# A change to a kernel

A Trainium2 kernel in raw Bass. Each change is traced through the code before it is run; then its result is given, and at the end why.

## The inputs

From the reference program:

~~~python
kernel_name = 'mk_gnn_resnorm_d2_gnn_r8_b2e21c'
~~~

The reference program's inputs, by name, type and shape:

~~~text
x: float32 [12500, 128]
src: int32 [212500]
dst: int32 [212500]
edge_type_8: int32 [212500]
edge_weight: float32 [212500]
L0_gnn_W_msg: float32 [128, 128]
L0_gnn_b_msg: float32 [128]
L0_gnn_W_out: float32 [128, 128]
L0_gnn_b_out: float32 [128]
L1_gnn_w1: float32 [8, 128, 128]
L1_gnn_sl1: float32 [128, 128]
L1_gnn_b1: float32 [128]
L1_gnn_w2: float32 [8, 128, 128]
L1_gnn_sl2: float32 [128, 128]
L1_gnn_b2: float32 [128]
~~~

## The kernel

This version passes the check below.

~~~python
from contextlib import ExitStack
import concourse.bass as bass
from concourse import mybir
P = 128
F32 = mybir.dt.float32
I32 = mybir.dt.int32
ALU = mybir.AluOpType
ACT = mybir.ActivationFunctionType
AX = mybir.AxisListType.X
UNROLL = 4
TPG = 8
HALF = TPG // 2
GROUP = TPG * P
ROWS = 104
NO_NODE = float(1 << 20)
LN_EPS = 1e-5
class Block:
    def __init__(self, b, first, u):
        self.b = b
        self.n = b + first
        self.u = u % UNROLL
class At:
    def __init__(self, s, u):
        self.s = s
        self.u = u
        self.static = isinstance(s, int)
    def block(self, behind, count, first=0):
        if self.static and not 0 <= self.s + self.u - behind < count:
            return None
        return Block(self.s + (self.u - behind), first, self.u - behind)
    def group(self, q, per_step, count, first=0):
        g = self.s * per_step + (self.u * per_step + q)
        if self.static and not 0 <= g < count:
            return None
        return Block(g, first, self.u * per_step + q)
def pipeline(eng, emit, steps, full):
    lo = -(-(full[0] + UNROLL) // UNROLL)
    hi = max(full[1] // UNROLL, lo)
    for s in range(lo * UNROLL):
        emit(At(s - s % UNROLL, s % UNROLL))
    if hi > lo:
        with eng.Fori(lo, hi) as i:
            for u in range(UNROLL):
                emit(At(i * UNROLL, u))
    for s in range(hi * UNROLL, steps):
        emit(At(s - s % UNROLL, s % UNROLL))
def need(eng, sem, value):
    if isinstance(value, int) and value <= 0:
        return
    eng.wait_ge(sem, value)
def build(nc, x, src, dst, edge_type, edge_weight, W_msg, b_msg, W_out, b_out,
          w1, sl1, b1, w2, sl2, b2, out):
    N, D = x.shape
    E = src.shape[0]
    R = w1.shape[0]
    assert D == P
    BLOCKS = -(-N // P)
    NP = BLOCKS * P
    TAIL = N - (BLOCKS - 1) * P
    GROUPS = -(-(-(-E // GROUP)) // UNROLL) * UNROLL
    EXTRA = -(-BLOCKS // UNROLL) * UNROLL
    SLOTS = -(-(GROUPS + EXTRA) // ROWS) * ROWS
    CHUNKS = SLOTS // ROWS
    assert GROUPS == 2 * ROWS and UNROLL % 2 == 0
    LAG = -(-(GROUPS // 2 * P - N) // P) + 1
    RD = R * D
    H = RD // 2
    ctx = ExitStack()
    with ctx:
        def sb(name, shape, dt=F32):
            return ctx.enter_context(nc.sbuf_tensor(name, shape, dt))
        def sem(name):
            return ctx.enter_context(nc.semaphore(name))
        def ring_sems(name, n):
            return [sem(f"{name}{i}") for i in range(n)]
        msg_table = nc.dram_tensor("msg_table", (N, D), F32, kind="Internal").ap()
        rel_tables = [nc.dram_tensor(f"rel_table{i}", (NP * R, D), F32, kind="Internal").ap()
                      for i in range(2)]
        x1_dram = nc.dram_tensor("x1_dram", (NP, D), F32, kind="Internal").ap()
        agg = sb("agg", [P, NP + P])
        msg_index = sb("msg_index", [P, SLOTS, TPG], I32)
        rel_index = sb("rel_index", [P, SLOTS, TPG], I32)
        place = sb("place", [P, SLOTS, TPG])
        weight = sb("weight", [P, SLOTS, TPG])
        base_row = sb("base_row", [1, SLOTS], I32)
        unfit_sb = sb("unfit_sb", [1, 1], I32)
        ident = sb("ident", [P, P])
        columns = sb("columns", [P, P])
        ones = sb("ones", [P, P])
        eps = sb("eps", [P, 1])
        wm = sb("wm", [P, D])
        wo = sb("wo", [P, D])
        bo = sb("bo", [1, D])
        bm = sb("bm", [P, D])
        wr = [sb(f"wr{i}", [P, RD]) for i in range(2)]
        ws = [sb(f"ws{i}", [P, D]) for i in range(2)]
        br = [sb(f"br{i}", [P, 1]) for i in range(2)]
        index = sb("index", [P, UNROLL, TPG], I32)
        rows = sb("rows", [P, UNROLL, TPG, D])
        onehot = sb("onehot", [P, 2, TPG, P])
        xin = sb("xin", [P, UNROLL, D])
        sums = sb("sums", [P, 2, P])
        y = sb("y", [P, 2, D])
        stats = sb("stats", [P, 2, 6])
        mv = sb("mv", [P, 2, 2])
        std = sb("std", [P, 2, 1])
        rstd = sb("rstd", [P, 2, 1])
        normed = sb("normed", [P, UNROLL, D])
        feat = sb("feat", [P, 2, P])
        tab = sb("tab", [P, UNROLL, RD])
        raws = [[sb(f"raw{c}_{a}", [P, GROUP], F32 if a == "weight" else I32)
                 for a in ("src", "dst", "type", "weight")] for c in range(2)]
        raw = raws[0]
        flt = [sb(f"flt_{a}", [P, GROUP]) for a in ("src", "rel", "place")]
        low = sb("low", [ROWS, CHUNKS])
        beyond = sb("beyond", [ROWS, 2])
        least = sb("least", [ROWS, 2])
        early = sb("early", [ROWS, 2])
        before = sb("before", [P, P])
        quads = rows[0:ROWS, :, :, :].rearrange("p u t (n f) -> p (u t n) f", f=4)
        sorted_dram = nc.dram_tensor("sorted_edges", (SLOTS * GROUP, 4), F32,
                                     kind="Internal").ap()
        member = sb("member", [P, BLOCKS])
        fill = sb("fill", [P, BLOCKS])
        fill_int = sb("fill_int", [P, BLOCKS], I32)
        rank = sb("rank", [P, BLOCKS])
        slot = sb("slot", [P, 1], I32)
        slot_f = sb("slot_f", [P, 1])
        quad = sb("quad", [P, 4])
        bank = [ctx.enter_context(nc.psum_tensor(f"bank{i}", [P, 512], F32)) for i in range(8)]
        ps_tab = [bank[0], bank[1]]
        ps_edge = [bank[2], bank[3]]
        ps_a = [bank[4], bank[5]]
        ps_t = [bank[6], bank[7]]
        s_const = sem("s_const")
        s_w = sem("s_w")
        s_raw = [ring_sems(f"s_raw{c}", 4) for c in range(2)]
        class LayoutSems:
            def __init__(self, name):
                self.clear = sem(f"{name}_clear")
                self.dve = sem(f"{name}_dve")
                self.flt = sem(f"{name}_flt")
                self.tr = sem(f"{name}_tr")
                self.te = sem(f"{name}_te")
                self.low = sem(f"{name}_low")
                self.cnt = sem(f"{name}_cnt")
                self.flag = sem(f"{name}_flag")
        lay, lay2 = LayoutSems("lay"), LayoutSems("lay2")
        s_quads = sem("s_quads")
        s_part = sem("s_part")
        s_partuse = sem("s_partuse")
        s_blank = sem("s_blank")
        s_blanked = sem("s_blanked")
        s_link = sem("s_link")
        s_member = sem("s_member")
        s_ranked = sem("s_ranked")
        s_quad = sem("s_quad")
        s_dealt = sem("s_dealt")
        s_start = sem("s_start")
        class NodeSems:
            def __init__(self, name, ln=False, table=False):
                if ln or not table or name == "msg":
                    self.xin = ring_sems(f"{name}_xin", UNROLL)
                    self.xuse = sem(f"{name}_xuse")
                if ln:
                    self.sums = sem(f"{name}_sums")
                    self.a = sem(f"{name}_a")
                    self.bn = sem(f"{name}_bn")
                    self.mv = sem(f"{name}_mv")
                    self.std = sem(f"{name}_std")
                    self.rstd = sem(f"{name}_rstd")
                    self.norm = sem(f"{name}_norm")
                    self.nst = ring_sems(f"{name}_nst", UNROLL)
                if table:
                    self.t = sem(f"{name}_t")
                    self.feat = sem(f"{name}_feat")
                    self.prod = sem(f"{name}_prod")
                    self.tabd = sem(f"{name}_tabd")
                    self.taba = sem(f"{name}_taba")
                    self.agg = sem(f"{name}_agg")
                    self.tst = ring_sems(f"{name}_tst", UNROLL)
        msg_sems = NodeSems("msg", table=True)
        node_sems = [NodeSems("n0", ln=True, table=True), NodeSems("n1", table=True),
                     NodeSems("n2", ln=True)]
        s_cut = sem("s_cut")
        s_pool_turn = sem("s_pool_turn")
        s_dve_turn = sem("s_dve_turn")
        s_zero = sem("s_zero")
        class EdgeSems:
            def __init__(self, name):
                self.index = sem(f"{name}_index")
                self.rows = [ring_sems(f"{name}_rows{k}", 2) for k in range(UNROLL)]
                self.hot = sem(f"{name}_hot")
                self.scaled = sem(f"{name}_scaled")
                self.relu = sem(f"{name}_relu")
                self.prod = sem(f"{name}_prod")
                self.added = sem(f"{name}_added")
        edge_main, edge_extra = EdgeSems("e"), EdgeSems("x")
        block = ctx.enter_context(nc.Block())
        IN_ORDER = 2
        LOADS = [1, 3]
        BATCHES = 8
        def load_edges(eng, c):
            if c:
                eng.wait_ge(lay.clear, 1)
            for k, a in enumerate((src, dst, edge_type, edge_weight)):
                left = min(E - c * ROWS * GROUP, ROWS * GROUP)
                full, part = divmod(left, GROUP)
                at, done = c * ROWS * GROUP, 0
                for m in ([full] if full == ROWS else [full // 16 * 16, full % 16]):
                    eng.dma_start(raws[c][k][done:done + m, :],
                                  a[at:at + m * GROUP].rearrange("(p n) -> p n", p=m)
                                  ).then_inc(s_raw[c][k], 16)
                    at, done = at + m * GROUP, done + m
                if part:
                    eng.dma_start(raws[c][k][done:done + 1, 0:part],
                                  a[at:at + part].rearrange("(p n) -> p n", p=1)
                                  ).then_inc(s_raw[c][k], 16)
        def load_sorted(eng):
            for c in range(CHUNKS):
                need(eng, lay2.tr, BATCHES * c)
                eng.dma_start(quads, sorted_dram[c * ROWS * GROUP:(c + 1) * ROWS * GROUP, :]
                              .rearrange("(p n) f -> p n f", p=ROWS)).then_inc(s_quads, 16)
        def dve_layout(sems, chunks, sorted_edges):
            link = [0]
            def linked(ins):
                ins.then_inc(sems.dve, 1)
                link[0] += 1
                nc.vector.wait_ge(sems.dve, link[0])
            if not sorted_edges:
                for k, empty in enumerate((0, int(NO_NODE), 0, 0)):
                    ins = nc.vector.memset(raws[1][k][96:ROWS, :], empty)
                ins.then_inc(sems.clear, 1)
            f_src, f_rel, f_place = (a[0:ROWS, :] for a in flt)
            for c in range(chunks):
                need(nc.vector, sems.tr, BATCHES * c)
                if sorted_edges:
                    e_src, e_dst, e_type = (quads[:, :, f] for f in range(3))
                    nc.vector.wait_ge(s_quads, 16 * (c + 1))
                else:
                    e_src, e_dst, e_type = (raws[c][f][0:ROWS, :] for f in range(3))
                    for k in range(3):
                        nc.vector.wait_ge(s_raw[c][k], 16 * LOADS[c])
                linked(nc.vector.tensor_reduce(out=low[:, c:c + 1], in_=e_dst, axis=AX,
                                               op=ALU.min))
                linked(nc.vector.tensor_scalar(low[:, c:c + 1], low[:, c:c + 1], float(N), None,
                                               ALU.min))
                linked(nc.vector.tensor_scalar(f_place, e_dst, low[:, c:c + 1], None,
                                               ALU.subtract))
                if not sorted_edges:
                    linked(nc.vector.tensor_scalar(f_src, f_place, float(P), None, ALU.is_ge))
                    linked(nc.vector.tensor_reduce(out=beyond[:, c:c + 1], in_=f_src, axis=AX,
                                                   op=ALU.add))
                    linked(nc.vector.tensor_tensor(out=early[:, c:c + 1], in0=low[:, c:c + 1],
                                                   in1=least[:, c:c + 1], op=ALU.is_lt))
                nc.vector.tensor_copy(f_src, e_src)
                nc.vector.scalar_tensor_tensor(out=f_rel, in0=e_src, scalar=float(R), in1=e_type,
                                               op0=ALU.mult, op1=ALU.add).then_inc(sems.flt, 1)
            nc.vector.wait_ge(sems.low, 1)
            ins = nc.vector.tensor_copy(base_row[0:1, 0:chunks * ROWS],
                                        bank[0][0:1, 0:chunks * ROWS])
            if not sorted_edges:
                nc.vector.wait_ge(sems.cnt, 1)
                ins = nc.vector.tensor_scalar(unfit_sb[0:1, 0:1], bank[1][0:1, 0:1],
                                              float(E - GROUPS * GROUP), None, ALU.add)
            ins.then_inc(sems.flag, 1)
        def pe_layout(sems, chunks, sorted_edges):
            batch = 0
            for c in range(chunks):
                e_weight = quads[:, :, 3] if sorted_edges else raws[c][3][0:ROWS, :]
                nc.tensor.wait_ge(sems.flt, c + 1)
                if not sorted_edges:
                    nc.tensor.wait_ge(s_raw[c][3], 16 * LOADS[c])
                for a in (flt[0][0:ROWS, :], flt[1][0:ROWS, :], flt[2][0:ROWS, :], e_weight):
                    for h in range(2):
                        need(nc.tensor, sems.te, batch - 7)
                        for j in range(HALF):
                            t = h * HALF + j
                            ins = nc.tensor.transpose(bank[batch % 8][:, j * ROWS:(j + 1) * ROWS],
                                                      a[:, t * P:(t + 1) * P],
                                                      ident[0:ROWS, 0:ROWS])
                        ins.then_inc(sems.tr, 1)
                        batch += 1
            need(nc.tensor, sems.te, batch)
            for c in range(chunks):
                ins = nc.tensor.matmul(bank[0][0:1, c * ROWS:(c + 1) * ROWS], low[:, c:c + 1],
                                       ident[0:ROWS, 0:ROWS], start=True, stop=True)
            ins.then_inc(sems.low, 1)
            if not sorted_edges:
                faults = [a[:, c:c + 1] for a in (beyond, early) for c in range(chunks)]
                for i, a in enumerate(faults):
                    ins = nc.tensor.matmul(bank[1][0:1, 0:1], a, ones[0:ROWS, 0:1], start=i == 0,
                                           stop=i == len(faults) - 1)
                ins.then_inc(sems.cnt, 1)
            nc.tensor.wait_ge(sems.flag, 1)
        def act_layout(sems, chunks):
            batch = 0
            for c in range(chunks):
                for a in (msg_index, rel_index, place, weight):
                    for h in range(2):
                        nc.scalar.wait_ge(sems.tr, batch + 1)
                        nc.scalar.activation(
                            a[:, c * ROWS:(c + 1) * ROWS, h * HALF:(h + 1) * HALF],
                            bank[batch % 8][:, 0:HALF * ROWS].rearrange("p (j g) -> p g j",
                                                                        j=HALF),
                            ACT.Copy).then_inc(sems.te, 1)
                        batch += 1
            nc.scalar.wait_ge(sems.te, batch)
        EP = max(d for d in range(1, P + 1) if E % d == 0)
        TILES = E // EP
        PARTS = -(-TILES // GROUP)
        while TILES % PARTS:
            PARTS += 1
        PT = TILES // PARTS
        def sync_sort(eng):
            eng.wait_ge(s_blank, 1)
            for c in range(CHUNKS):
                eng.dma_start(sorted_dram[c * ROWS * GROUP:(c + 1) * ROWS * GROUP, :]
                              .rearrange("(p n) f -> p n f", p=ROWS), quads
                              ).then_inc(s_blanked, 16)
            for n in range(2 * PARTS):
                need(eng, s_partuse, n)
                for k, a in enumerate((src, dst, edge_type, edge_weight)):
                    a = a.rearrange("(p t) -> p t", p=EP)
                    at = (n % PARTS) * PT
                    eng.dma_start(raw[k][0:EP, 0:PT], a[:, at:at + PT]).then_inc(s_part, 16)
            eng.wait_ge(s_dealt, 16 * TILES)
            load_sorted(eng)
            eng.wait_ge(lay2.tr, BATCHES * CHUNKS)
            eng.wait_ge(s_quads, 16 * CHUNKS)
        def dve_sort():
            v = nc.vector
            links = [0]
            def linked(ins):
                ins.then_inc(s_link, 1)
                links[0] += 1
                v.wait_ge(s_link, links[0])
            v.wait_ge(lay.te, BATCHES * IN_ORDER)
            linked(v.memset(quads, 0.0))
            v.memset(quads[:, :, 1:2], NO_NODE).then_inc(s_blank, 1)
            linked(v.memset(fill[:, :], 0.0))
            for n in range(2 * PARTS):
                deal = n >= PARTS
                v.wait_ge(s_part, 4 * 16 * (n + 1))
                for k in range(3):
                    ins = v.tensor_copy(flt[k][0:EP, 0:PT], raw[k][0:EP, 0:PT])
                linked(ins)
                linked(v.tensor_scalar(raw[0][0:EP, 0:PT], raw[1][0:EP, 0:PT], P.bit_length() - 1,
                                       None, ALU.logical_shift_right))
                if n == PARTS:
                    linked(v.tensor_scalar(fill[:, :], fill[:, :], float(GROUP - 1), None,
                                           ALU.add))
                    linked(v.tensor_copy(fill_int[:, :], fill[:, :]))
                    shift = GROUP.bit_length() - 1
                    linked(v.tensor_scalar(fill_int[:, :], fill_int[:, :], shift, shift,
                                           ALU.logical_shift_right, ALU.logical_shift_left))
                    linked(v.tensor_copy(fill[:, :], fill_int[:, :]))
                    v.sem_inc(s_start, 1)
                    v.wait_ge(s_start, 2)
                    linked(v.tensor_copy(sums[0:BLOCKS, 0, :], bank[2][0:BLOCKS, 0:P]))
                    v.sem_inc(s_start, 1)
                    v.wait_ge(s_start, 4)
                    linked(v.tensor_copy(fill[:, :], bank[3][:, 0:BLOCKS]))
                first, each = links[0], 7 if deal else 2
                with v.Fori(0, PT) as t:
                    step = [0]
                    def then(ins):
                        ins.then_inc(s_link, 1)
                        step[0] += 1
                        v.wait_ge(s_link, t * each + (first + step[0]))
                    col = bass.ds(t, 1)
                    then(v.tensor_scalar(member[0:EP, :], columns[0:EP, 0:BLOCKS],
                                         raw[0][0:EP, col], None, ALU.is_equal))
                    v.sem_inc(s_member, 1)
                    v.wait_ge(s_ranked, t + (n * PT + 1))
                    if deal:
                        then(v.tensor_tensor(out=rank[0:EP, :], in0=bank[0][0:EP, 0:BLOCKS],
                                             in1=fill[0:EP, :], op=ALU.add))
                        then(v.tensor_tensor(out=rank[0:EP, :], in0=rank[0:EP, :],
                                             in1=member[0:EP, :], op=ALU.mult))
                        then(v.tensor_reduce(out=slot_f[0:EP, :], in_=rank[0:EP, :], axis=AX,
                                             op=ALU.add))
                        then(v.tensor_copy(slot[0:EP, :], slot_f[0:EP, :]))
                        for f, a in enumerate(flt):
                            v.tensor_copy(quad[0:EP, f:f + 1], a[0:EP, col])
                        then(v.tensor_copy(quad[0:EP, 3:4], raw[3][0:EP, col]))
                        v.sem_inc(s_quad, 1)
                        v.wait_ge(s_dealt, t * 16 + (16 * (n - PARTS) * PT + 16))
                    then(v.tensor_tensor(out=fill[:, :], in0=fill[:, :],
                                         in1=bank[1][:, 0:BLOCKS], op=ALU.add))
                    each_is = step[0]
                assert each_is == each
                links[0] += each * PT
                v.sem_inc(s_partuse, 1)
        def pe_sort():
            p = nc.tensor
            for n in range(2 * PARTS):
                if n == PARTS:
                    p.wait_ge(s_start, 1)
                    p.transpose(bank[2][0:BLOCKS, 0:P], fill[:, :], ident[:, :]
                                ).then_inc(s_start, 1)
                    p.wait_ge(s_start, 3)
                    p.matmul(bank[3][:, 0:BLOCKS], sums[0:BLOCKS, 0, :],
                             before[0:BLOCKS, 0:BLOCKS], start=True, stop=True
                             ).then_inc(s_start, 1)
                with p.Fori(0, PT) as t:
                    p.wait_ge(s_member, t + (n * PT + 1))
                    p.matmul(bank[0][0:EP, 0:BLOCKS], before[0:EP, 0:EP], member[0:EP, :],
                             start=True, stop=True)
                    p.matmul(bank[1][:, 0:BLOCKS], ones[0:EP, :], member[0:EP, :],
                             start=True, stop=True).then_inc(s_ranked, 1)
        def pool_sort():
            g = nc.gpsimd
            g.wait_ge(s_blanked, 16 * CHUNKS)
            with g.Fori(0, TILES) as t:
                g.wait_ge(s_quad, t + 1)
                pass_waits(g, s_pool_turn)
                g.indirect_dma_start(sorted_dram,
                                     bass.IndirectOffsetOnAxis(ap=slot[0:EP, :], axis=0),
                                     quad[0:EP, :], None).then_inc(s_dealt, 16)
        def pass_waits(eng, sem):
            eng.sem_inc(sem, 1)
        def rows_in(st):
            return TAIL if isinstance(st.b, int) and st.b == BLOCKS - 1 else P
        def span(st, n=P):
            if isinstance(st.b, int):
                return slice(st.b * P, st.b * P + n)
            return bass.ds(st.b * P, n)
        def loaded(st):
            return (st.n - st.u + UNROLL) * (16 // UNROLL)
        IDX_LEAD = 2
        def group_cols(a, st, lead):
            return a[:, at_index(st.b + lead), :]
        def at_index(b, size=1):
            return slice(b, b + size) if isinstance(b, int) else bass.ds(b, size)
        def gathered(st):
            return (st.n - st.u + UNROLL) * (16 * HALF // UNROLL)
        def act_index(layer, sems, st, lead):
            table_index = msg_index if layer == 0 else rel_index
            for h in range(2):
                need(nc.scalar, sems.rows[st.u][h], gathered(st) - 16 * HALF)
            nc.scalar.activation(index[:, st.u:st.u + 1, :], group_cols(table_index, st, lead),
                                 ACT.Copy).then_inc(sems.index, 1)
        def act_relu(layer, sems, st):
            if layer:
                return
            for h in range(2):
                nc.scalar.wait_ge(sems.scaled, st.n * 2 + (h + 1))
                v = rows[:, st.u, h * HALF:(h + 1) * HALF, :]
                nc.scalar.activation(v, v, ACT.Relu).then_inc(sems.relu, 1)
        def pool_gather(layer, sems, st, lead):
            table = msg_table if layer == 0 else rel_tables[layer - 1]
            nc.gpsimd.wait_ge(sems.index, st.n + 1)
            need(nc.gpsimd, sems.prod, st.n - UNROLL + 1)
            pass_waits(nc.gpsimd, s_pool_turn)
            for t in range(TPG):
                nc.gpsimd.indirect_dma_start(
                    rows[:, st.u, t, :], None, table,
                    bass.IndirectOffsetOnAxis(ap=index[:, st.u, t:t + 1], axis=0)
                ).then_inc(sems.rows[st.u][t // HALF], 16)
        def dve_group(layer, sems, st, lead):
            k = st.u % 2
            need(nc.vector, sems.prod, st.n - 1)
            nc.vector.tensor_tensor(
                out=onehot[:, k, :, :],
                in0=columns[:, :].unsqueeze(1).to_broadcast([P, TPG, P]),
                in1=group_cols(place, st, lead).rearrange("p o t -> p (o t)").unsqueeze(2)
                .to_broadcast([P, TPG, P]),
                op=ALU.is_equal).then_inc(sems.hot, 1)
            if layer == 0:
                w = group_cols(weight, st, lead)
                for h in range(2):
                    nc.vector.wait_ge(sems.rows[st.u][h], gathered(st))
                    for j in range(HALF):
                        t = h * HALF + j
                        ins = nc.vector.scalar_tensor_tensor(
                            out=rows[:, st.u, t, :], in0=rows[:, st.u, t, :],
                            scalar=w[:, 0, t:t + 1], in1=bm[:, :], op0=ALU.mult, op1=ALU.add)
                    ins.then_inc(sems.scaled, 1)
        def dve_add(sems, st, lead):
            k = st.u % 2
            base = nc.vector.value_load(base_row[0:1, at_index(st.b + lead)], min_val=0,
                                        max_val=N)
            nc.vector.wait_ge(sems.prod, st.n + 1)
            need(nc.vector, sems.added, st.n)
            window = agg[:, bass.ds(base, P)]
            nc.vector.tensor_tensor(out=window, in0=window, in1=ps_edge[k][:, 0:P],
                                    op=ALU.add).then_inc(sems.added, 1)
        def pe_group(layer, sems, st):
            k = st.u % 2
            nc.tensor.wait_ge(sems.hot, st.n + 1)
            need(nc.tensor, sems.added, st.n - 1)
            for h in range(2):
                if layer == 0:
                    nc.tensor.wait_ge(sems.relu, st.n * 2 + (h + 1))
                else:
                    nc.tensor.wait_ge(sems.rows[st.u][h], gathered(st))
                for j in range(HALF):
                    t = h * HALF + j
                    ins = nc.tensor.matmul(ps_edge[k][:, 0:P], rows[:, st.u, t, :],
                                           onehot[:, k, t, :], start=t == 0, stop=t == TPG - 1)
            ins.then_inc(sems.prod, 1)
        def edge_step(eng, layer, sems, at, per_step, groups, lead, first):
            for q in range(per_step):
                st = at.group(q, per_step, groups, first)
                if eng is nc.scalar:
                    if at.static and at.s + at.u == 0 and q == 0:
                        for g in range(IDX_LEAD):
                            act_index(layer, sems, Block(g, first, g), lead)
                    ahead = at.group(q + IDX_LEAD, per_step, groups, first)
                    if ahead is not None:
                        act_index(layer, sems, ahead, lead)
                    if st is not None:
                        act_relu(layer, sems, st)
                elif eng is nc.vector:
                    if st is not None:
                        dve_group(layer, sems, st, lead)
                    last = at.group(q - 1, per_step, groups, first)
                    if last is not None:
                        dve_add(sems, last, lead)
                elif st is not None:
                    if eng is nc.gpsimd:
                        pool_gather(layer, sems, st, lead)
                    elif eng is nc.tensor:
                        pe_group(layer, sems, st)
        def edge_loop(eng, layer, sems, groups, lead, first):
            pipeline(eng, lambda at: edge_step(eng, layer, sems, at, 1, groups, lead, first),
                     groups + (eng is nc.vector), (1, groups - IDX_LEAD))
        QUAD = 4
        SHEET = QUAD * P
        SHEETS = -(-N // SHEET)
        CUT = (N - (SHEETS - 1) * SHEET) // QUAD
        assert N % QUAD == 0
        sheet_in = tab[:, :, 0:QUAD * D]
        sheet_out = tab[:, :, QUAD * D:2 * QUAD * D]
        sheet_feat = rows[:, 0:2, 0:QUAD, :].rearrange("p k u n -> p k (u n)")
        def parts(st):
            return CUT if isinstance(st.b, int) and st.b == SHEETS - 1 else P
        def move_sheet(eng, st, slot, dram, load, semaphores):
            r = parts(st)
            runs = [(0, r)] if r % 16 == 0 else [(0, r // 16 * 16), (r // 16 * 16, r)]
            for n, (p0, p1) in enumerate(runs):
                if p0 == p1:
                    continue
                far = dram[at_index(st.b * SHEET + p0 * QUAD, (p1 - p0) * QUAD), :].rearrange(
                    "(p u) d -> p (u d)", u=QUAD)
                side = slot[p0:p1, st.u, :]
                to, of = (side, far) if load else (far, side)
                eng.dma_start(to, of).then_inc(semaphores[st.u] if n == 0 else s_cut, 16)
        def load_sheet(eng, st):
            need(eng, msg_sems.xuse, st.n - UNROLL + 1)
            move_sheet(eng, st, sheet_in, x, True, msg_sems.xin)
        def message_table(eng):
            s = msg_sems
            def emit(at):
                st = at.block(0, SHEETS)
                if eng is nc.sync and st is not None:
                    eng.wait_ge(s.tabd, st.n + 1)
                    move_sheet(eng, st, sheet_out, msg_table, False, s.tst)
                    ahead = at.block(-UNROLL, SHEETS)
                    if ahead is not None:
                        load_sheet(eng, ahead)
                if eng is nc.tensor and st is not None:
                    r = parts(st)
                    eng.wait_ge(s.xin[st.u], loaded(st))
                    if r % 16:
                        eng.wait_ge(s_cut, 16)
                    need(eng, s.feat, st.n - 1)
                    for u in range(QUAD):
                        ins = eng.transpose(ps_t[st.u % 2][:, u * P:u * P + r],
                                            sheet_in[0:r, st.u, u * D:(u + 1) * D],
                                            ident[0:r, 0:r])
                    ins.then_inc(s.xuse, 1)
                if eng is nc.scalar and st is not None:
                    eng.wait_ge(s.xuse, st.n + 1)
                    need(eng, s.prod, st.n - 1)
                    w = slice(0, parts(st))
                    to, of = (a.rearrange("p (u n) -> p u n", u=QUAD)[:, :, w]
                              for a in (sheet_feat[:, st.u % 2, :], ps_t[st.u % 2][:, :]))
                    eng.activation(to, of, ACT.Copy).then_inc(s.feat, 1)
                if eng is nc.vector and st is not None:
                    r = parts(st)
                    eng.wait_ge(s.prod, st.n + 1)
                    need(eng, s.tst[st.u], loaded(st) - 16)
                    eng.tensor_copy(sheet_out[0:r, st.u, :], ps_a[st.u % 2][0:r, :]
                                    ).then_inc(s.tabd, 1)
                st = at.block(1, SHEETS)
                if eng is nc.tensor and st is not None:
                    r = parts(st)
                    eng.wait_ge(s.feat, st.n + 1)
                    need(eng, s.tabd, st.n - 1)
                    for u in range(QUAD):
                        ins = eng.matmul(ps_a[st.u % 2][0:r, u * D:(u + 1) * D],
                                         sheet_feat[:, st.u % 2, u * P:u * P + r], wm[:, :],
                                         start=True, stop=True)
                    ins.then_inc(s.prod, 1)
            late = 1 if eng is nc.tensor else 0
            early = UNROLL if eng is nc.sync else 0
            pipeline(eng, emit, SHEETS + late, (late, SHEETS - 1 - early))
        PRODUCTS = (3, 0)
        LAST_STAGE = (4, 1, 2)
        LOAD_AHEAD = 2
        def act_nodes(layer, stage):
            sems = node_sems[layer]
            st = stage(PRODUCTS[layer] + 1) if layer < 2 else None
            if st is not None:
                k = st.u % 2
                nc.scalar.wait_ge(sems.prod, st.n + 1)
                need(nc.scalar, sems.tst[st.u], loaded(st) - 16)
                nc.scalar.activation(tab[:, st.u, H:RD], ps_tab[1][:, :], ACT.Copy
                                     ).then_inc(sems.taba, 1)
                nc.scalar.activation(agg[:, span(st)], ps_t[k][:, P:2 * P], ACT.Identity,
                                     bias=br[layer][:, :]).then_inc(sems.agg, 1)
            st = stage(0)
            if st is not None:
                k = st.u % 2
                if layer == 1:
                    need(nc.scalar, sems.prod, st.n - 1)
                    nc.scalar.activation(feat[:, k, :], agg[:, span(st)], ACT.Relu
                                         ).then_inc(sems.feat, 1)
                else:
                    need(nc.scalar, sems.a, st.n - 1)
                    nc.scalar.activation(sums[:, k, :], agg[:, span(st)],
                                         ACT.Copy if layer == 0 else ACT.Relu
                                         ).then_inc(sems.sums, 1)
            st = stage(3) if layer == 0 else None
            if st is not None:
                k = st.u % 2
                nc.scalar.wait_ge(sems.t, st.n + 1)
                need(nc.scalar, sems.prod, st.n - 1)
                nc.scalar.activation(feat[:, k, :], ps_t[k][:, 0:P], ACT.Copy
                                     ).then_inc(sems.feat, 1)
            st = stage(1)
            if st is not None and layer != 1:
                k = st.u % 2
                nc.scalar.wait_ge(sems.mv, st.n + 1)
                need(nc.scalar, sems.rstd, st.n - 1)
                nc.scalar.activation(std[:, k, :], mv[:, k, 1:2], ACT.Sqrt, bias=eps[:, :]
                                     ).then_inc(sems.std, 1)
        def pe_nodes(layer, stage):
            sems = node_sems[layer]
            st = stage(0) if layer != 1 else None
            if st is not None:
                k = st.u % 2
                nc.tensor.wait_ge(sems.sums, st.n + 1)
                need(nc.tensor, sems.xuse, st.n - 1)
                if layer == 0:
                    nc.tensor.matmul(ps_a[k][:, 0:D], sums[:, k, :], wo[:, :], start=True,
                                     stop=False)
                    ins = nc.tensor.matmul(ps_a[k][:, 0:D], ones[0:1, :], bo[0:1, :],
                                           start=False, stop=True)
                else:
                    ins = nc.tensor.transpose(ps_a[k][:, 0:D], sums[:, k, :], ident[:, :])
                ins.then_inc(sems.a, 1)
            st = stage(2) if layer == 0 else None
            if st is not None:
                k = st.u % 2
                nc.tensor.wait_ge(sems.norm, st.n + 1)
                need(nc.tensor, sems.feat, st.n - 1)
                need(nc.tensor, sems.agg, st.n - 1)
                nc.tensor.transpose(ps_t[k][:, 0:P], normed[:, st.u, :], ident[:, :]
                                    ).then_inc(sems.t, 1)
            st = stage(PRODUCTS[layer]) if layer < 2 else None
            if st is not None:
                k = st.u % 2
                nc.tensor.wait_ge(sems.feat, st.n + 1)
                need(nc.tensor, sems.tabd, st.n)
                need(nc.tensor, sems.agg, st.n)
                for h in range(2):
                    nc.tensor.matmul(ps_tab[h][:, :], feat[:, k, :],
                                     wr[layer][:, h * H:(h + 1) * H], start=True, stop=True)
                nc.tensor.matmul(ps_t[k][:, P:2 * P], ws[layer][:, :], feat[:, k, :],
                                 start=True, stop=True).then_inc(sems.prod, 1)
        def dve_nodes(layer, stage):
            sems = node_sems[layer]
            st = stage(PRODUCTS[layer] + 1) if layer < 2 else None
            if st is not None:
                nc.vector.wait_ge(sems.prod, st.n + 1)
                need(nc.vector, sems.tst[st.u], loaded(st) - 16)
                nc.vector.tensor_copy(tab[:, st.u, 0:H], ps_tab[0][:, :]).then_inc(sems.tabd, 1)
            st = stage(2) if layer != 1 else None
            if st is not None:
                k = st.u % 2
                nc.vector.wait_ge(sems.std, st.n + 1)
                nc.vector.reciprocal(rstd[:, k, :], std[:, k, :]).then_inc(sems.rstd, 1)
                nc.vector.wait_ge(sems.rstd, st.n + 1)
                need(nc.vector, sems.nst[st.u], loaded(st) - 16)
                if layer == 0:
                    need(nc.vector, sems.t, st.n - UNROLL + 1)
                nc.vector.tensor_scalar(normed[:, st.u, :], y[:, k, :], mv[:, k, 0:1],
                                        rstd[:, k, :], ALU.subtract, ALU.mult
                                        ).then_inc(sems.norm, 1)
            st = stage(1) if layer != 1 else None
            if st is not None:
                k = st.u % 2
                nc.vector.wait_ge(sems.xin[st.u], loaded(st))
                nc.vector.wait_ge(sems.a, st.n + 1)
                need(nc.vector, sems.norm, st.n - 1)
                nc.vector.scalar_tensor_tensor(
                    out=y[:, k, :], in0=ps_a[k][:, 0:D], scalar=0.0, in1=xin[:, st.u, :],
                    op0=ALU.max, op1=ALU.add).then_inc(sems.xuse, 1)
                nc.vector.wait_ge(sems.xuse, st.n + 1)
                nc.vector.bn_stats(stats[:, k, :], y[:, k, :]).then_inc(sems.bn, 1)
                nc.vector.wait_ge(sems.bn, st.n + 1)
                pass_waits(nc.vector, s_dve_turn)
                nc.vector.bn_aggr(mv[:, k, :], stats[:, k, :]).then_inc(sems.mv, 1)
        def sync_nodes(layer, stage):
            sems = node_sems[layer]
            st = stage(-LOAD_AHEAD) if layer != 1 else None
            if st is not None:
                r = rows_in(st) if layer == 0 else P
                need(nc.sync, sems.xuse, st.n - UNROLL + 1)
                nc.sync.dma_start(xin[0:r, st.u, :], (x if layer == 0 else x1_dram)[span(st, r), :]
                                  ).then_inc(sems.xin[st.u], 16)
            st = stage(PRODUCTS[layer] + 1) if layer < 2 else None
            if st is not None:
                nc.sync.wait_ge(sems.tabd, st.n + 1)
                nc.sync.wait_ge(sems.taba, st.n + 1)
                table = rel_tables[layer].rearrange("(n r) d -> n (r d)", r=R)
                nc.sync.dma_start(table[span(st), :], tab[:, st.u, :]).then_inc(sems.tst[st.u], 16)
            st = stage(2) if layer != 1 else None
            if st is not None:
                nc.sync.wait_ge(sems.norm, st.n + 1)
                r = P if layer == 0 else rows_in(st)
                to = x1_dram if layer == 0 else out
                nc.sync.dma_start(to[span(st, r), :], normed[0:r, st.u, :]
                                  ).then_inc(sems.nst[st.u], 16)
        def node_step(eng, layer, at, lag):
            run = {nc.scalar: act_nodes, nc.tensor: pe_nodes, nc.vector: dve_nodes,
                   nc.sync: sync_nodes}.get(eng)
            if run is not None:
                run(layer, lambda j: at.block(lag + j, BLOCKS))
        def node_loop(eng, layer):
            last = LOAD_AHEAD + LAST_STAGE[layer]
            pipeline(eng, lambda at: node_step(eng, layer, at, LOAD_AHEAD), BLOCKS + last,
                     (last, BLOCKS - 1))
        def fused_loop(eng, layer):
            def emit(at):
                edge_step(eng, layer, edge_main, at, 2, GROUPS, 0, layer * GROUPS)
                if eng is nc.scalar:
                    st = at.block(LAG, BLOCKS)
                    if st is not None:
                        done = at.s * 2 + (at.u * 2 + 1)
                        if at.static:
                            done = min(done, GROUPS)
                        eng.wait_ge(edge_main.added, done + layer * GROUPS)
                node_step(eng, layer, at, LAG)
            last = LAG + LAST_STAGE[layer]
            if eng is nc.gpsimd:
                pipeline(eng, emit, GROUPS // 2, (0, GROUPS // 2))
            elif eng is nc.sync:
                pipeline(eng, emit, BLOCKS + last, (last, BLOCKS - 1 + LAG - LOAD_AHEAD))
            else:
                pipeline(eng, emit, BLOCKS + last, (last, (GROUPS - IDX_LEAD) // 2))
        def all_stored(eng, ring, blocks=BLOCKS):
            for u in range(UNROLL):
                eng.wait_ge(ring[u], 16 * len(range(u, blocks, UNROLL)))
        def tables_ready(eng, layer):
            if layer == 0:
                all_stored(eng, msg_sems.tst, SHEETS)
                need(eng, s_cut, 32 if CUT % 16 else 0)
            else:
                all_stored(eng, node_sems[layer - 1].tst)
        def layers(eng, unfit):
            def before_edges(layer):
                if eng is nc.gpsimd:
                    tables_ready(eng, layer)
                if eng is nc.vector and layer:
                    eng.wait_ge(node_sems[layer - 1].agg, BLOCKS)
            def before_nodes(layer):
                if eng is nc.sync and layer == 2:
                    all_stored(eng, node_sems[0].nst)
            with eng.If(unfit == 0):
                for layer in range(3):
                    before_edges(layer)
                    before_nodes(layer)
                    fused_loop(eng, layer)
            with eng.If(unfit != 0):
                for layer in range(3):
                    before_edges(layer)
                    if eng is not nc.sync:
                        edge_loop(eng, layer, edge_main, GROUPS, 0, layer * GROUPS)
                        eng.wait_ge(edge_main.added, (layer + 1) * GROUPS)
                        edge_loop(eng, layer, edge_extra, EXTRA, GROUPS, layer * EXTRA)
                        eng.wait_ge(edge_extra.added, (layer + 1) * EXTRA)
                    before_nodes(layer)
                    if eng is not nc.gpsimd:
                        node_loop(eng, layer)
        def window_check(eng):
            eng.wait_ge(lay.flag, 1)
            return eng.value_load(unfit_sb[0:1, 0:1], min_val=0, max_val=GROUPS * GROUP)
        weights = (
            (wm[:, :], W_msg), (wo[:, :], W_out), (bo[:, :], b_out.unsqueeze(0)),
            (bm[:, :], b_msg.partition_broadcast(P)),
            (ws[0][:, :], sl1), (ws[1][:, :], sl2),
            (br[0][:, :], b1.unsqueeze(1)), (br[1][:, :], b2.unsqueeze(1)),
            (wr[0][:, :].rearrange("p (r e) -> p r e", r=R), w1.rearrange("r d e -> d r e")),
            (wr[1][:, :].rearrange("p (r e) -> p r e", r=R), w2.rearrange("r d e -> d r e")))
        WEIGHTS = 16 * len(weights)
        @block.sync
        def _(eng):
            load_edges(eng, 0)
            load_edges(eng, 1)
            for b in range(UNROLL):
                load_sheet(eng, Block(b, 0, b))
            unfit = window_check(eng)
            with eng.If(unfit != 0):
                sync_sort(eng)
            message_table(eng)
            layers(eng, unfit)
            for ring in (node_sems[0].tst, node_sems[0].nst, node_sems[1].tst, node_sems[2].nst):
                all_stored(eng, ring)
        @block.gpsimd
        def _(eng):
            eng.iota(columns[:, :], [[1, P]], base=0, channel_multiplier=0,
                     allow_small_or_imprecise_dtypes=True)
            eng.iota(least[:, :], [[ROWS * P // 2, IN_ORDER]], base=P // 2 - LAG * P,
                     channel_multiplier=P // 2, allow_small_or_imprecise_dtypes=True)
            eng.memset(ones[:, :], 1.0)
            eng.memset(eps[:, :], LN_EPS)
            eng.memset(ident[:, :], 0.0).then_inc(s_const, 1)
            eng.wait_ge(s_const, 1)
            eng.affine_select(out=ident[:, :], in_=ident[:, :], compare_op=ALU.not_equal,
                              fill=1.0, base=0, pattern=[[-1, P]], channel_multiplier=1)
            eng.affine_select(out=before[:, :], in_=ones[:, :], compare_op=ALU.is_ge,
                              fill=0.0, base=-1, pattern=[[1, P]], channel_multiplier=-1
                              ).then_inc(s_const, 1)
            eng.memset(agg[:, :], 0.0).then_inc(s_zero, 1)
            unfit = window_check(eng)
            with eng.If(unfit != 0):
                pool_sort()
            layers(eng, unfit)
        @block.vector
        def _(eng):
            eng.wait_ge(s_const, 2)
            dve_layout(lay, IN_ORDER, False)
            unfit = window_check(eng)
            with eng.If(unfit != 0):
                dve_sort()
                dve_layout(lay2, CHUNKS, True)
                eng.wait_ge(lay2.te, BATCHES * CHUNKS)
                eng.wait_ge(lay2.flag, 1)
            message_table(eng)
            eng.wait_ge(s_zero, 1)
            eng.wait_ge(lay.te, BATCHES * IN_ORDER)
            eng.wait_ge(s_w, WEIGHTS)
            layers(eng, unfit)
        @block.tensor
        def _(eng):
            eng.wait_ge(s_const, 2)
            pe_layout(lay, IN_ORDER, False)
            unfit = window_check(eng)
            with eng.If(unfit != 0):
                pe_sort()
                pe_layout(lay2, CHUNKS, True)
            eng.wait_ge(s_w, WEIGHTS)
            message_table(eng)
            layers(eng, unfit)
        @block.scalar
        def _(eng):
            for to, a in weights:
                eng.dma_start(to, a).then_inc(s_w, 16)
            act_layout(lay, IN_ORDER)
            unfit = window_check(eng)
            with eng.If(unfit != 0):
                act_layout(lay2, CHUNKS)
            message_table(eng)
            eng.wait_ge(s_w, WEIGHTS)
            layers(eng, unfit)
_INS = ['x', 'src', 'dst', 'edge_type_8', 'edge_weight', 'L0_gnn_W_msg', 'L0_gnn_b_msg',
        'L0_gnn_W_out', 'L0_gnn_b_out', 'L1_gnn_w1', 'L1_gnn_sl1', 'L1_gnn_b1', 'L1_gnn_w2',
        'L1_gnn_sl2', 'L1_gnn_b2']
def kernel(**inputs):
    import numpy as _np
    import concourse.bacc as _bacc
    from concourse import mybir as _mybir
    from concourse.bass_utils import run_bass_kernel_spmd as _run
    nc = _bacc.Bacc("TRN2", target_bir_lowering=False, num_devices=1)
    arrays, args = {}, []
    for name in _INS:
        a = _np.ascontiguousarray(inputs[name])
        arrays[f"in_{name}_dram"] = a
        args.append(nc.dram_tensor(f"in_{name}_dram", a.shape, _mybir.dt.from_np(a.dtype),
                                   kind="ExternalInput").ap())
    args.append(nc.dram_tensor("out_0_dram", inputs["x"].shape, _mybir.dt.float32,
                               kind="ExternalOutput").ap())
    build(nc, *args)
    r = _run(nc, [arrays], core_ids=[0])
    return r.results[0]["out_0_dram"]
~~~

## The check

Each version is built for the chip and then run in the instruction-level simulator with its race detector on. The run must end, and the outputs must be finite and agree with the reference within bounds. A version can fail by a data race, a semaphore race, a deadlock, NaN or inf, wrong values, a read of memory that it has not written, or a refusal by the build. The simulator fills memory that was never written with NaN and refuses most reads of bytes that still belong to an earlier tile.

## Change 1, to the kernel above

~~~diff
--- before.py
+++ after.py
@@ -132,6 +132,8 @@
         ps_edge = [bank[2], bank[3]]
         ps_a = [bank[4], bank[5]]
         ps_t = [bank[6], bank[7]]
+        ps_columns = bank[2][:, 256:256 + P]
+        ps_bm = bank[3][:, 256:256 + D]
         s_const = sem("s_const")
         s_w = sem("s_w")
         s_raw = [ring_sems(f"s_raw{c}", 4) for c in range(2)]
@@ -186,6 +188,7 @@
         s_pool_turn = sem("s_pool_turn")
         s_dve_turn = sem("s_dve_turn")
         s_zero = sem("s_zero")
+        s_spread = sem("s_spread")
         class EdgeSems:
             def __init__(self, name):
                 self.index = sem(f"{name}_index")
@@ -463,7 +466,7 @@
             need(nc.vector, sems.prod, st.n - 1)
             nc.vector.tensor_tensor(
                 out=onehot[:, k, :, :],
-                in0=columns[:, :].unsqueeze(1).to_broadcast([P, TPG, P]),
+                in0=ps_columns.unsqueeze(1).to_broadcast([P, TPG, P]),
                 in1=group_cols(place, st, lead).rearrange("p o t -> p (o t)").unsqueeze(2)
                 .to_broadcast([P, TPG, P]),
                 op=ALU.is_equal).then_inc(sems.hot, 1)
@@ -475,7 +478,7 @@
                         t = h * HALF + j
                         ins = nc.vector.scalar_tensor_tensor(
                             out=rows[:, st.u, t, :], in0=rows[:, st.u, t, :],
-                            scalar=w[:, 0, t:t + 1], in1=bm[:, :], op0=ALU.mult, op1=ALU.add)
+                            scalar=w[:, 0, t:t + 1], in1=ps_bm, op0=ALU.mult, op1=ALU.add)
                     ins.then_inc(sems.scaled, 1)
         def dve_add(sems, st, lead):
             k = st.u % 2
@@ -844,6 +847,9 @@
             eng.wait_ge(s_zero, 1)
             eng.wait_ge(lay.te, BATCHES * IN_ORDER)
             eng.wait_ge(s_w, WEIGHTS)
+            eng.tensor_copy(ps_columns, columns[:, :])
+            eng.tensor_copy(ps_bm, bm[:, :]).then_inc(s_spread, 1)
+            eng.wait_ge(s_spread, 1)
             layers(eng, unfit)
         @block.tensor
         def _(eng):
~~~

### Trace

1. The diff, hunk by hunk.
 - Two aliases: `ps_columns` = bank 2, columns 256:384, and `ps_bm` = bank 3, columns 256:384. `ps_edge` already uses columns 0:128 of both banks.
 - One new semaphore, `s_spread`.
 - `dve_group`: `in0` of the one-hot compare moves from SBUF `columns` to bank 2.
 - `dve_group`, layer 0: `in1` of the message scaling moves from SBUF `bm` to bank 3.
 - Vector block: two copies into the aliases, an increment and a wait, before `layers`.

2. Are the operands legal? A bank holds 512 fp32, so 256:384 fits and each alias stays in one bank. Writes are fp32. The PSUM page of the Trainium skill allows a VectorE instruction one tensor input from PSUM. The compare has `in1` = `place` in SBUF. The scaling has `in0` = `rows` in SBUF, and its scalar comes from `weight` in SBUF. Both are legal.

3. Are the sources ready at the two copies? `columns` is made before the second `s_const` increment, and the vector block waits for 2. `bm` arrives by DMA, covered by `eng.wait_ge(s_w, WEIGHTS)` just above. The copies are followed by `wait_ge(s_spread, 1)`, and the increment sits on the later one of an in-order engine. The first reads are therefore behind the writes.

4. Are banks 2 and 3 still in use by others at the copies? Layout transposes fill all eight banks, and ACT empties them. Vector waits for `lay.te` = 16, and on the sort path for `lay2.te` = BATCHES * CHUNKS. `message_table` uses banks 4 to 7. PE's first edge matmul waits for `sems.hot` >= 1, which comes after the copies. Nothing collides here.

5. Does a later matmul destroy the constants? `pe_group` writes `ps_edge[k][:, 0:P]` with `start=t == 0`. By the PSUM page, that flag clears written-bits over the whole 2 KiB bank but leaves the data. Node work uses banks 0, 1 and 4 to 7. Columns 256:384 keep their values, so wrong values from overwriting are excluded.

6. Can PE write bank 2 while VectorE reads it? Layer 0, first trips:
 - n=0: vector reads bank 2 for the one-hot and increments `hot` to 1. It then scales half 0 (reading bank 3), `scaled`=1, and half 1, `scaled`=2.
 - PE, n=0, k=0: `hot` >= 1 holds, and `need(added, -1)` emits nothing. After `relu` >= 1 it issues four matmuls into bank 2, after `relu` >= 2 four more, then `prod`=1.
 - n=1, vector: `need(nc.vector, sems.prod, st.n - 1)` has value 0 and emits no wait. The one-hot compare reads bank 2 at once, after the half-1 scaling. `dve_add` for group 0, which waits for `prod` >= 1, comes only after `dve_group` of 1.
 So the compare of group 1 and the matmuls of group 0 are both on bank 2, all 128 partitions, with no order between them.

7. Middle trip, n=101: vector waits for `prod` >= 100, meaning group 99 is finished. Group 100 (k=0, bank 2) may be running on PE while the compare for 101 reads bank 2. At n=100, the layer-0 scaling reads bank 3 while PE may still write group 99 into bank 3. In layers 1 and 2 the compare still reads bank 2 for every n, and PE waits only for gathered rows and `hot`. The last group, 207, compares in bank 2 with group 206 (even, bank 2) free to be in flight. The pattern repeats throughout.

8. Do disjoint columns excuse it? The PSUM page says any two engines on one bank and quadrant at once raise a collision, disjoint columns included, and the reader can get wrong data. The old code kept apart by bank: `dve_add` reads bank 2+(n-1)%2 after `prod`, while PE goes on in the other bank. `need(nc.tensor, sems.agg, st.n - 1)` before the transpose into `ps_t[k][:, 0:P]` likewise guards ACT's read of columns 128:256 in the same bank. `ps_edge` double-buffering no longer separates the engines.

9. Could the new code hang? The new wait follows its own increment on the same engine, and no other wait changed. No cycle arises, and the count of `s_spread` is met once.

10. Weighing: placement, values and the new semaphore close. The unordered PE write against the VectorE read in bank 2 does not, and it appears from group 1 of layer 0. The remaining doubt is whether the detector judges by bank or by bytes; by bytes, columns 0:128 and 256:384 are disjoint and the version would pass. The forecast is a PSUM bank conflict.

Verdict before the run: it fails with a data race (chance of passing: 14 in 100).

### Result

The version failed with a data race.

~~~text
PsumBankConflict: PSUM bank conflict (core 0): DVE READ(bank2) and the earlier PE WRITE(bank2) both use PSUM bank 2, partitions 0-31, and nothing orders them: the earlier instruction is PE instruction #274 and engine DVE is only synchronized with PE instructions through #270.
Prior Instruction I-14081 :  PE Matmult out=[dt.float32@bank2_set:[[512, 128], [1, 128]]] in=[dt.float32@onehot_set+384:[[2048, 128], [1, 128]], dt.float32@rows_set+384:[[4096, 128], [1, 128]]] start_tensor_calc=False stop_tensor_calc=False tile_size=(128, 128) tile_position=(0, 0) 
Current Instruction I-5737 : DVE TensorTensor out=[dt.float32@onehot_set+1024:[[2048, 128], [1, 1024]]] in=[dt.float32@bank2_set+256:[[512, 128], [0, 8], [1, 128]], dt.float32@place_set+8:[[2496, 128], [1, 8], [0, 128]]] op=AluOpType.is_equal  update:S[e_hot]++1
~~~

## Trying a fix

Step 6 found it: DVE I-5737 is the group 1 compare (onehot +1024, place +8) reading bank2 +256; PE I-14081 is a group 0 matmul. Step 7's bank 3 scaling has the same slip. Both constants need a bank without PE writes: bank 3, with edge sums serialized in bank 2.

~~~diff
--- before.py
+++ after.py
@@ -130,9 +130,9 @@
         bank = [ctx.enter_context(nc.psum_tensor(f"bank{i}", [P, 512], F32)) for i in range(8)]
         ps_tab = [bank[0], bank[1]]
-        ps_edge = [bank[2], bank[3]]
+        ps_edge = [bank[2], bank[2]]
         ps_a = [bank[4], bank[5]]
         ps_t = [bank[6], bank[7]]
-        ps_columns = bank[2][:, 256:256 + P]
-        ps_bm = bank[3][:, 256:256 + D]
+        ps_columns = bank[3][:, 256:256 + P]
+        ps_bm = bank[3][:, 384:384 + D]
         s_const = sem("s_const")
         s_w = sem("s_w")
@@ -493,5 +493,5 @@
             k = st.u % 2
             nc.tensor.wait_ge(sems.hot, st.n + 1)
-            need(nc.tensor, sems.added, st.n - 1)
+            need(nc.tensor, sems.added, st.n)
             for h in range(2):
                 if layer == 0:
~~~

After the copies only VectorE touches bank 3, and 384:512 fits. PE group n now waits for added >= n, so the add of group n-1 has left bank 2. That add follows compare and scaling n and needs only matmuls through n-1, so no cycle appears. Its next increment needs prod n+1, behind the new wait. A later fault hidden by the early stop is the remaining risk. Chance of passing: 90 in 100.

The patched version passed the check.

The check finds no data race once both constants sit in bank 3 and PE waits for `added` at n; it was not run on a chip. It cures the fault and keeps both PSUM operands. Given up is the overlap of group n's matmuls with the add of group n-1 and, in layer 0, of its first four matmuls with the half-1 scaling of group n, which VectorE issues before that add. The move of the constants and the single edge bank were not tested apart. "Both constants need a bank without PE writes" is too strict: waits that order each read against the matmuls in its bank would also meet the rule. By the code, bank 5 could be freed instead, with the `ps_a` results of the node work only in bank 4 behind `xuse` at n, and the two copies of the constants behind a VectorE wait for the message table's last `tabd`.

## Why change 1 failed

The deciding rule is in the Trainium skill's PSUM page: two engines must not access the same bank and quadrant at the same time, even at disjoint columns.

Before the change the compare and the scaling read SBUF `columns` and `bm`, so VectorE's only edge read of banks 2 and 3 was `dve_add`, behind `prod`.

A chip would be harmed when the two accesses overlap: the page reports `PSUM_COLLISION` and mostly wrong data for colliding reads (this kernel not run on a chip).

The trace in hindsight. The forecast was right. Step 6 decided it, finding the very pair the message prints, and step 8 supplied the rule on disjoint columns.

Step 7 is false in "PE waits only for gathered rows and `hot`": `pe_group` also has `need(nc.tensor, sems.added, st.n - 1)`. That wait orders group n after `dve_add` of n-2, so it does not order group n's matmuls against the compare of n+1.

The message settles step 10's doubt: the detector judges by bank. Step 7's second hazard, group 100's scaling reading bank 3 against group 99's matmuls, was not reported in the failing run. The patched version lacks it, since its edge matmuls all write bank 2.

To carry over. When a constant operand is moved into free columns of a PSUM bank, check every engine that uses any column of that bank, in the constant's quadrants, for the constant's whole life. A double-buffering wait such as `prod` at n-1 permits the other buffer's matmuls to run, so it does not order them against a read of their bank.
